# A change to a kernel

A Trainium2 kernel in raw Bass. Each change is traced through the code before it is run; then its result is given, and at the end why.

## The inputs

From the reference program:

~~~python
kernel_name = 'mk_conv_preact_d4_conv_nchw32_r2_b2d618'
~~~

The reference program's inputs, by name, type and shape:

~~~text
x: float32 [4, 32, 256, 256]
L0_conv_weight: float32 [32, 32, 3, 3]
L0_conv_bias: float32 [32]
L1_conv_weights1: float32 [32, 32, 32, 32]
L1_conv_weights2: float32 [32, 32, 32, 32]
L2_conv_conv_w: float32 [32, 32]
L2_conv_conv_b: float32 [32]
L3_conv_conv_w: float32 [1152, 201]
L3_conv_bn_gamma: float32 [1152]
L3_conv_bn_beta: float32 [1152]
L3_conv_bn_mean: float32 [1152]
L3_conv_bn_var: float32 [1152]
~~~

## The kernel

This version passes the check below. Parts that the changes do not touch are left out, as marked.

~~~python
from contextlib import ExitStack
import concourse.bass as bass
from concourse import mybir
ALU = mybir.AluOpType
ACT = mybir.ActivationFunctionType
AX = mybir.AxisListType
F32 = mybir.dt.float32
BF16 = mybir.dt.bfloat16
F32R = mybir.dt.float32r
ds = bass.ds
B, C, H, W = 4, 32, 256, 256
P = 128
HO, WO = H // 2, W // 2
PW = WO + 2
IMG_N = (HO + 2) * PW
MODES = 32
RT = 4
NT = HO // RT
TILE = RT * WO
NPOOL = 5
KW = 52
TAPS3 = 9
FEAT = C * 3
EPS = 1e-5
NCH, CR = 8, 16
CN = CR * WO
L1PE = NT + 8 + 2
NPAIR = NT // 2
RP = 2 * RT
STRIP = (RP + 2) * PW
ARENA = 24064
LINKS = 152
WR_DONE = (1, 0, 4, 6, 2, 3, 5, 7)
WR_DVE = (1, 4, 6)
MIX_ROWS = 20
MAXV = 127.0
MAGIC = 12582912.0
MAX_ROWS = [(0, 0), (0, 2), (2, 0), (2, 2), (1, 0), (1, 2), (0, 1), (2, 1), (1, 1)]
CST = {}
# ... lines 40 to 44 left out
CST_N = _n
def shifts(radius, m, n):
    found = [(d, 2 * d + m - n + radius) for d in (-1, 0, 1)]
    found = [(d, k) for d, k in found if 0 <= k <= 2 * radius]
    return found[0][0], found[0][1], len(found)
def pool_windows(parity):
    return [(i * H // NPOOL - parity + 1) // 2 for i in range(NPOOL)]
def build(nc, x, w0, b0, w2, b2, mixw, w3a, w3b, bn, cst, out):
    with ExitStack() as ctx:
        def sb(name, n, dt=F32):
            return ctx.enter_context(nc.sbuf_tensor(name, [P, n], dt))
        def sem(name):
            return ctx.enter_context(nc.semaphore(name))
# ... lines 58 to 60 left out
        img = sb("img", IMG_N)
        consts = sb("consts", CST_N)
        w0q = sb("w0q", 288, BF16)
        taps0 = sb("taps0", 9 * P, BF16)
        w2r = sb("w2r", P)
        w3h = [sb(f"w3h{k}", 9 * P, F32R) for k in range(2)]
        w3l = [sb(f"w3l{k}", 9 * P, F32R) for k in range(2)]
        bnst = sb("bnst", NT * 6)
        small = sb("small", 160)
        psum = ctx.enter_context(nc.psum_tensor("psum", [P, 8, 512], F32))
        SMALL_BANK = 6
        gn_dram = nc.dram_tensor("gn_dram", (P, IMG_N), F32, kind="Internal").ap()
        mx_dram = nc.dram_tensor("mx_dram", (TAPS3, HO * WO), F32, kind="Internal").ap()
        grid = img[:, :].rearrange("p (r w) -> p r w", w=PW)
        def rows(r, n, c=1, w=WO):
            return grid[:, ds(r, n), c:c + w]
        def tile4(ap):
            return ap.rearrange("p (r w) -> p r w", w=WO)
        def cs(name, p0=0, p1=P):
            return consts[p0:p1, CST[name][0]:CST[name][1]]
        def wk(off, n, p0=0, p1=P):
            return work[p0:p1, off:off + n]
        used = [0]
        def col(n=1):
            used[0] += n
            assert used[0] <= 160
            return small[:, used[0] - n:used[0]]
# ... lines 88 to 95 left out
        zero = sb("zero", 64)
        def wkr(off, n):
            return workr[:, off:off + n]
        xa = [wk(4096 * k, 4096) for k in range(2)]
        junk = [wk(8192 + 2048 * k, 2048).bitcast(BF16) for k in range(2)]
        bnrow = [wk(1152 * k, 1152) for k in range(8)]
        zrow = wk(9216, 1152)
        w3_raw = [wk(12288 + 1152 * k, 1152) for k in range(2)]
        w0f = wk(14592, 288)
        q16 = work[:, 0:IMG_N // 2].bitcast(BF16)
        qgrid = q16.rearrange("p (r w) -> p r w", w=PW)
        ybuf = [wk(8450 + 2048 * k, 2048) for k in range(2)]
# ... lines 108 to 132 left out
        s2_t = wk(11700, 2 * 8 * PW)
        f1_t = wk(13784, 2 * TILE)
        f2_t = wk(14808, 2 * TILE)
        feath = [[wkr(15832 + TILE * (4 * k + f), TILE) for f in range(2)] for k in range(2)]
        featl = [[wkr(15832 + TILE * (4 * k + 2 + f), TILE) for f in range(2)] for k in range(2)]
        pd_t = [wk(19928 + 512 * k, 512) for k in range(6)]
        acc_t = [wk(23000 + 512 * k, 512) for k in range(2)]
        mxt = wk(19928, 512)
        mz = wk(20440, 512)
        s_const, s_fill = sem("s_const"), sem("s_fill")
        s_xa = [sem(f"s_xa{k}") for k in range(2)]
        s_minmax, s_sums = sem("s_minmax"), sem("s_sums")
        s_mom0, s_mom0ps, s_var0, s_root0 = sem("s_mom0"), sem("s_mom0ps"), sem("s_var0"), sem("s_root0")
        s_amax, s_amaxps, s_adiag, s_adps = sem("s_amax"), sem("s_amaxps"), sem("s_adiag"), sem("s_adps")
        s_bnrow, s_bnvar, s_bnroot, s_w3, s_biasrow = (sem("s_bnrow"), sem("s_bnvar"), sem("s_bnroot"),
                                                       sem("s_w3"), sem("s_biasrow"))
# ... lines 149 to 162 left out
        s_gn3, s_gnd = sem("s_gn3"), sem("s_gnd")
        s_mxp, s_mxr, s_mxz, s_mxd = sem("s_mxp"), sem("s_mxr"), sem("s_mxz"), sem("s_mxd")
        s_striph, s_stripl, s_ones = sem("s_striph"), sem("s_stripl"), sem("s_ones")
        s_inr = [sem(f"s_inr{k}") for k in range(2)]
        s_ins, s_inm, s_half, s_fmax, s_hi, s_lo, s_two = (sem("s_ins"), sem("s_inm"), sem("s_half"), sem("s_fmax"),
                                                           sem("s_hi"), sem("s_lo"), sem("s_two"))
        s_y3, s_pd, s_acc = sem("s_y3"), sem("s_pd"), sem("s_acc")
        s_out = [sem(f"s_out{k}") for k in range(2)]
        s_held, s_res, s_ident = sem("s_held"), sem("s_res"), sem("s_ident")
        def hold(eng, s, value):
            eng.wait_ge(s, value)
            eng.sem_inc(s_held, 1)
        V, A, G, T = nc.vector, nc.scalar, nc.gpsimd, nc.tensor
        sbk = psum[:, SMALL_BANK, :]
        class Chain:
            def __init__(self, eng, s, base):
                self.eng, self.s, self.base, self.n = eng, s, base, 0
            def __call__(self, ins):
                self.n += 1
                ins.then_inc(self.s, 1)
                self.eng.wait_ge(self.s, self.base + self.n)
        block = ctx.enter_context(nc.Block())
        @block.sync
        def _(sp):
            for dst, src in ((consts[:, :], cst), (w0f, w0), (b0c, b0), (w2r[:, :], w2), (b2c, b2),
                             (w3_raw[0][0:FEAT + TAPS3, :], w3a), (w3_raw[1][0:FEAT, :], w3b)):
                sp.dma_start(dst, src).then_inc(s_const, 16)
            chunks = x.rearrange("b p (i n) -> p b i n", n=4096)
            sp.sem_inc(s_minmax, 2)
# ... lines 192 to 201 left out
            sp.wait_ge(s_zero, 1)
            sp.dma_start(mx_dram.rearrange("a n -> (a n)").rearrange("(p n) -> p n", p=P), zrow).then_inc(s_mx0, 16)
            sp.wait_ge(s_w3, 1)
            sp.dma_start(w3_raw[0][105:106, :], bnrow[5][96:97, :]).then_inc(s_biasrow, 16)
            sp.wait_ge(s_biasrow, 16)
            sp.wait_ge(s_mx0, 16)
            with sp.Fori(0, B) as b:
                for e in range(NCH):
                    sp.wait_ge(s_res, b * NT + (4 * e + 4))
                    sp.dma_start(rows(1 + CR * e, CR),
                                 x[b, :, CN * e:CN * (e + 1)].rearrange("p (r w) -> p r w", w=WO)
                                 ).then_inc(s_x[e], 16)
                for k in range(2):
                    hold(sp, s_out[k], b * (8 * NT) + 1)
                for k in range(8):
                    if k == 2:
                        hold(sp, s_l1pe, b * L1PE + (NT + 8))
                    if k == 4:
# ... lines 220 to 226 left out
                    for d in range(2):
                        sp.dma_start(mixed2[64 * s:64 * s + 64, 512 * d:512 * d + 512],
                                     mixed[64 * d:64 * d + 64, :]).then_inc(s_dup, 16)
                for e in range(NCH):
                    sp.wait_ge(s_gn3, b * NCH + (e + 1))
                    r0 = 0 if e == 0 else 1 + CR * e
                    r1 = HO + 2 if e == NCH - 1 else 1 + CR * (e + 1)
                    sp.dma_start(gn_dram[:, r0 * PW:r1 * PW], img[:, r0 * PW:r1 * PW]).then_inc(s_gnd, 16)
                byq = gn_dram.rearrange("(q c) n -> c q n", q=4)
                def load_rows(u8):
                    for jj in range(3):
                        m2, off = (0, 1) if jj == 1 else (1, jj // 2)
                        sp.dma_start(
                            s1_t[32 * jj:32 * jj + 32, :].rearrange("p (q n) -> p q n", q=2)[:, :, 0:9 * PW - 2],
                            byq[:, 2 * m2:2 * m2 + 2, ds(u8 * PW + off, 9 * PW - 2)]).then_inc(s_ins, 16)
                    for i in range(3):
                        m1, off = (0, PW) if i == 1 else (1, PW * (i // 2))
                        sp.dma_start(
                            s2_t[32 * i:32 * i + 32, :].rearrange("p (q n) -> p q n", q=2),
                            byq[:, m1:m1 + 3:2, ds(u8 * PW + off, 8 * PW)]).then_inc(s_ins, 16)
                def load_pixels(u8, k):
                    for n in range(4):
                        sp.dma_start(r_t[k][32 * n:32 * n + 32, :].rearrange("p (q n) -> p q n", q=4),
                                     byq[:, :, ds(u8 * PW, 9 * PW)]).then_inc(s_inr[k], 16)
                def load_maxima(u8):
                    sp.dma_start(f1_t[FEAT:FEAT + TAPS3, :], mx_dram[:, ds(u8 * WO, RP * WO)]).then_inc(s_inm, 16)
                def load_next(j, p):
                    u8 = j * (2 * RP) + RP * (p + 1)
                    hold(sp, s_fmax, b * NT + j * 4 + (2 * p + 2))
                    load_rows(u8)
                    hold(sp, s_pd, b * (9 * NT) + j * 36 + (18 * p + 18))
                    load_pixels(u8, (p + 1) % 2)
                    hold(sp, s_hi, b * (2 * NT) + j * 8 + (4 * p + 4))
                    hold(sp, s_lo, b * (2 * NT) + j * 8 + (4 * p + 4))
                    load_maxima(u8)
                hold(sp, s_gnd, b * (16 * NCH) + 16 * NCH)
                load_rows(0)
                load_pixels(0, 0)
                sp.wait_ge(s_mxz, b + 1)
                for n, (i, jj) in enumerate(MAX_ROWS):
                    q, r0, c0 = 2 * (jj != 1) + (i != 1), int(i == 0), int(jj == 0)
                    sp.dma_start(mx_dram[n].rearrange("(r w) -> r w", w=WO)[r0:HO, c0:WO],
                                 mz[0:HO - r0, q * WO:q * WO + WO - c0]).then_inc(s_mxd, 16)
                hold(sp, s_mxd, b * (16 * TAPS3) + 16 * TAPS3)
                sp.wait_ge(s_ones, b + 1)
                load_maxima(0)
                with sp.Fori(0, NPAIR // 2 - 1) as j:
                    load_next(j, 0)
                    load_next(j, 1)
# ... lines 276 to 279 left out
        def _(pe):
            def bank(n):
                return psum[:, n, :]
            def image_row(r):
                return img[:, r * PW + 1:r * PW + 1 + WO]
            pe.sem_inc(s_t0, 2)
            pe.wait_ge(s_const, 16 * 7)
            pe.wait_ge(s_mom0, 1)
            T.matmul(sbk[:, 0:8], cs("group"), st8, start=True, stop=True).then_inc(s_mom0ps, 1)
            pe.wait_ge(s_amax, 1)
            T.transpose(sbk[0:2, 128:256], amax2, cs("ident")).then_inc(s_amaxps, 1)
            pe.wait_ge(s_adiag, 1)
            T.matmul(sbk[:, 256:258], ones_row[0:2, :], adiag[0:2, :], start=True, stop=True).then_inc(s_adps, 1)
            pe.wait_ge(s_biasrow, 16)
            def group_stats(b, g):
                pe.wait_ge(s_gnin, b * 3 + (g + 1))
                T.matmul(sbk[:, 0:2], cs("group"), mv, start=True, stop=True).then_inc(s_gnps, 1)
            with pe.Fori(0, B) as b:
                with pe.Fori(0, NCH) as e:
                    for v in range(4):
                        if v == 0:
                            pe.wait_ge(s_q, b * (NCH + 1) + e + 1)
                        if v == 3:
                            pe.wait_ge(s_q, b * (NCH + 1) + e + 2)
                        pe.wait_ge(s_t0, b * NT + e * 4 + (v + 1))
                        for s in range(9):
                            mm = T.matmul(bank(v % 2), taps0[:, P * s:P * s + P],
                                          qgrid[:, ds(e * CR + (v * RT + s // 3), RT), s % 3:s % 3 + WO],
                                          start=(s == 0), stop=(s == 8))
                        mm.then_inc(s_conv0, 1)
                group_stats(b, 0)
                pe.wait_ge(s_x1, b * NT + (NT + 2))
                for g in range(NT):
                    if g >= 4:
                        pe.wait_ge((s_l1act, s_l1dve)[g % 2], b * 20 + (g // 2 - 1))
                    for r in range(RT):
                        mm = T.transpose(bank(2 + g % 4)[:, P * r:P * r + P], image_row(RT * g + r + 1), cs("ident"))
                    mm.then_inc(s_l1pe, 1)
                dw = cs("dftw").rearrange("p (m f) -> p m f", m=2)
                for g in range(8):
# ... lines 320 to 325 left out
                    for c in range(8):
                        for m2 in range(2):
                            at = (64 * m2 + 32 * m1 + c0 + c) * HO
                            mm = T.matmul(bank(2 + g % 4)[:, 64 * c:64 * c + 64], xt[:, at:at + HO], dw[:, m2, :],
                                          start=(m2 == 0), stop=(m2 == 1))
                    mm.then_inc(s_l1pe, 1)
                pe.wait_ge(s_row, b + 1)
                T.matmul(sbk[:, 64:96], lrow[0:C, 0:128], cs("ident", 0, C)[:, 0:C], start=True, stop=True)
# ... lines 334 to 375 left out
                with pe.Fori(0, NT // 4) as j:
                    for v in range(4):
# ... lines 378 to 382 left out
                        for s in range(9):
                            r0, c0 = (v % 2) * RT + s // 3, s % 3
                            for n, (wt, img_part) in enumerate(((taps2h, hi), (taps2h, lo), (taps2l, hi))):
                                mm = T.matmul(bank(2 + v), wt[:, P * s:P * s + P],
                                              img_part[:, r0:r0 + RT, c0:c0 + WO],
                                              start=(s + n == 0), stop=(s + n == 10))
                        mm.then_inc(s_conv2, 1)
                group_stats(b, 2)
                for g in range(NT):
                    if g % 4 == 0:
                        pe.wait_ge(s_gn3, b * NCH + (g // 4 + 1))
                    if g >= 2:
                        pe.wait_ge(s_mxr, b * NT + (g - 1))
                    for r in range(RT):
                        mm = T.transpose(bank(4 + g % 2)[:, P * r:P * r + P], image_row(RT * g + r + 1), cs("ident"))
                    mm.then_inc(s_mxp, 1)
                pe.wait_ge(s_mxr, b * NT + NT)
                for q in range(4):
                    mm = T.transpose(bank(4)[:, P * q:P * q + P], mxt[:, P * q:P * q + P], cs("ident"))
                mm.then_inc(s_mxp, 1)
                with pe.Fori(0, NT // 2) as j:
                    for k in range(2):
                        pe.wait_ge(s_hi, b * (2 * NT) + j * 4 + (2 * k + 2))
                        pe.wait_ge(s_lo, b * (2 * NT) + j * 4 + (2 * k + 2))
                        for n in range(9):
                            m = 9 * k + n
                            pe.wait_ge(s_pd, b * (9 * NT) + j * 18 + (m + 13))
                            for f, kr in ((0, FEAT + TAPS3 + 1), (1, FEAT)):
                                for i, (wt, ft) in enumerate(((w3h, feath), (w3h, featl), (w3l, feath))):
                                    mm = T.matmul(bank(m % 6), wt[f][0:kr, P * n:P * n + P], ft[k][f][0:kr, :],
                                                  start=(f + i == 0), stop=(f + i == 3))
                            mm.then_inc(s_y3, 1)
        @block.scalar
        def _(act):
            act.sem_inc(s_ident, 1)
            act.sem_inc(s_res, NT)
            with act.Fori(0, B) as b:
                for i in range(4):
                    act.wait_ge(s_xa[i % 2], b * 32 + (16 * (i // 2) + 16))
                    act.wait_ge(s_ident, b * 4 + (i + 1))
                    A.activation(junk[0], xa[i % 2], ACT.Identity, accum_out=sm[:, ds(b * 4 + i, 1)]).then_inc(s_ident, 1)
                    act.wait_ge(s_sums, b * 4 + (i + 2))
                    A.activation(junk[1], xa[i % 2], ACT.Square, accum_out=sq[:, ds(b * 4 + i, 1)]).then_inc(s_sums, 1)
            act.wait_ge(s_var0, 1)
            A.activation(sd0, ve0, ACT.Sqrt).then_inc(s_root0, 1)
            act.wait_ge(s_bnvar, 1)
            A.activation(bnrow[4], bnrow[3], ACT.Sqrt).then_inc(s_bnroot, 1)
            def root(b, g):
                act.wait_ge(s_ve, b * 3 + (g + 1))
                A.activation(sd, ve, ACT.Sqrt).then_inc(s_sd, 1)
            with act.Fori(0, B) as b:
# ... lines 434 to 454 left out
                def clear(r0, r1, half):
                    p0 = 64 * half
                    A.copy(gsp[p0:p0 + 64, r0:r1, 64 - p0:128 - p0],
                           zero[p0:p0 + 64, :].unsqueeze(1).to_broadcast([64, r1 - r0, 64])).then_inc(s_gz, 1)
# ... lines 459 to 465 left out
                for g in range(16):
                    act.wait_ge(s_inv, b * 16 + (g + 1))
                    A.copy(gsp[0:64, :, 0:64].rearrange("p r (m o) -> p o m r", m=2)[:, 2 * g:2 * g + 2, :, :],
                           psum[0:64, 2 + g % 4, :].rearrange("p (o m r) -> p o m r", o=2, m=2)).then_inc(s_inva, 1)
                root(b, 1)
                act.wait_ge(s_fsp, b + 1)
                for h in range(2):
                    A.copy(fbc[:, 400 * h:400 * h + 400], psum[:, 4 + h, 0:400]).then_inc(s_fbc, 1)
                def strip_high(r, k):
                    A.copy(striph[k], img[:, ds(r * PW, STRIP)]).then_inc(s_striph, 1)
                strip_high(0, 0)
                strip_high(RP, 1)
# ... lines 478 to 483 left out
                for e in range(NCH):
                    A.activation(rows(1 + CR * e, CR), rows(1 + CR * e, CR), ACT.Identity, bias=nmr, scale=rstd
                                 ).then_inc(s_gn3, 1)
                act.wait_ge(s_mxp, b * (NT + 1) + (NT + 1))
                A.copy(mz, psum[:, 4, :]).then_inc(s_mxz, 1)
                def high(j, k, free=True):
                    if free:
                        act.wait_ge(s_y3, b * (9 * NT) + j * 18 + (9 * k - 9))
                    for f, (src, kr) in enumerate(((f1_t, FEAT + TAPS3 + 1), (f2_t, FEAT))):
                        act.wait_ge(s_fmax, b * NT + j * 2 + (f + 1))
                        if f == 0:
                            act.wait_ge(s_inm, b * (16 * NPAIR) + j * 16 + 16)
                        A.copy(feath[k][f][0:kr, :], src[0:kr, TILE * k:TILE * k + TILE]).then_inc(s_hi, 1)
                def restore(j, k):
                    act.wait_ge(s_out[k], b * (8 * NT) + j * 16 + 1)
                    A.activation(tile4(acc_t[k]), rows(j * (2 * RT) + (k * RT + 1), RT),
                                 ACT.Identity, bias=mom[:, 0:1], scale=std).then_inc(s_res, 1)
                def store(j, k):
                    act.wait_ge(s_acc, b * (8 * NT) + j * 16 + (8 * k + 16))
                    act.dma_start(out[b, :, ds(j * (2 * TILE) + k * TILE, TILE)], acc_t[k]).then_inc(s_out[k], 16)
                for k in range(2):
                    high(0, k, free=False)
# ... lines 506 to 514 left out
        def _(pool):
            pool.sem_inc(s_acc, 8)
            pool.sem_inc(s_out[0], 1)
            pool.sem_inc(s_out[1], 1)
            G.memset(ones_row[:, :], 1.0).then_inc(s_fill, 1)
            G.memset(zero[:, :], 0.0).then_inc(s_fill, 1)
            G.memset(taps0[:, :], 0.0).then_inc(s_fill, 1)
            G.memset(img[:, :], 0.0).then_inc(s_fill, 1)
            pool.wait_ge(s_minmax, 2 + 16)
            pool.wait_ge(s_sums, 2 + 16)
            G.memset(zrow, 0.0).then_inc(s_zero, 1)
            with pool.Fori(0, B) as b:
                hold(pool, s_spec, b + 1)
                with pool.Fori(0, 2) as j:
                    for k in range(8):
                        if k not in WR_DVE:
                            pool.wait_ge(s_w[k], b * 32 + j * 16 + 16)
                            G.tensor_tensor(wr[k], wr[k], spec, ALU.mult).then_inc(s_prod, 1)
                with pool.Fori(0, NT // 2) as j:
                    for k in range(2):
                        for n in range(1, 9):
                            if n == 1:
                                pool.wait_ge(s_two, b * NT + j * 2 + (k + 1))
                                pool.wait_ge(s_res, b * NT + j * 2 + (NT + k + 1))
                            else:
                                pool.wait_ge(s_pd, b * (9 * NT) + j * 18 + (9 * k + n + 19))
                                pool.wait_ge(s_acc, b * (8 * NT) + j * 16 + (8 * k + n + 7))
                            G.tensor_tensor(acc_t[k], acc_t[k], pd_t[(9 * k + n) % 6], ALU.add).then_inc(s_acc, 1)
        @block.vector
        def _(v):
# ... lines 545 to 548 left out
            with v.Fori(0, B) as b:
                for i in range(4):
                    v.wait_ge(s_xa[i % 2], b * 32 + (16 * (i // 2) + 16))
                    V.tensor_reduce(mx[:, ds(b * 4 + i, 1)], xa[i % 2], AX.X, ALU.max)
                    V.tensor_reduce(mn[:, ds(b * 4 + i, 1)], xa[i % 2], AX.X, ALU.min).then_inc(s_minmax, 1)
            v.wait_ge(s_minmax, 2 + 16)
            v.wait_ge(s_sums, 2 + 16)
            v.wait_ge(s_const, 16 * 7)
            v.wait_ge(s_fill, 4)
            def by_batch(ap):
                return ap.rearrange("p (b i) -> p b i", i=4)
            def rsqrt(link, r, var, root, t):
                link(V.reciprocal(r, root))
                link(V.tensor_tensor(t, r, r, ALU.mult))
                link(V.tensor_tensor(t, t, var, ALU.mult))
                link(V.tensor_scalar(t, t, -0.5, 1.5, ALU.mult, ALU.add))
                link(V.tensor_tensor(r, r, t, ALU.mult))
# ... lines 566 to 568 left out
            pre(V.tensor_reduce(st8[:, 4:8], by_batch(sq), AX.X, ALU.add))
            V.tensor_scalar(st8, st8, 1.0 / (HO * WO), None, ALU.mult).then_inc(s_mom0, 1)
            v.wait_ge(s_mom0ps, 1)
            pre(V.tensor_copy(mu0, sbk[:, 0:4]))
            pre(V.tensor_tensor(ve0, mu0, mu0, ALU.mult))
            pre(V.tensor_tensor(ve0, sbk[:, 4:8], ve0, ALU.subtract))
            V.tensor_scalar(ve0, ve0, 0.0, EPS, ALU.max, ALU.add).then_inc(s_var0, 1)
            v.wait_ge(s_root0, 1)
            rsqrt(pre, rs0, ve0, sd0, a0)
# ... lines 578 to 585 left out
            V.tensor_scalar(adiag[0:2, :], cs("ident", 0, 2)[:, 0:2], tmp1[0:2, :], None, ALU.mult).then_inc(s_adiag, 1)
# ... lines 587 to 598 left out
            def place_taps(taps, radius, one):
                ts = taps.rearrange("p (dy dx n o) -> p dy dx n o", dy=3, dx=3, n=4)
                for m2 in range(2):
                    for m1 in range(2):
                        for n2 in range(2):
                            for n1 in range(2):
                                dy, ky, ny = shifts(radius, m1, n1)
                                dx, kx, nx = shifts(radius, m2, n2)
                                p0 = 64 * m2 + 32 * m1
                                last = one(ts[p0:p0 + 32, dy + 1:dy + 1 + ny, dx + 1:dx + 1 + nx, 2 * n2 + n1, :],
                                           p0, ky, ny, kx, nx)
                return last
# ... lines 611 to 623 left out
            V.scalar_tensor_tensor(out=bnrow[5], in0=bnrow[1], scalar=1.0 / TAPS3, in1=bnrow[7],
                                   op0=ALU.mult, op1=ALU.subtract).then_inc(s_w3, 1)
            v.wait_ge(s_biasrow, 16)
            for f, kr in ((0, n + 1), (1, FEAT)):
                pre(V.tensor_copy(w3h[f][0:kr, :], w3_raw[f][0:kr, :]))
                pre(V.tensor_tensor(w3l[f][0:kr, :], w3_raw[f][0:kr, :], w3h[f][0:kr, :].bitcast(F32), ALU.subtract))
            v.wait_ge(s_mx0, 16)
            with v.Fori(0, B) as b:
                link = Chain(v, s_link, b * LINKS)
                def group_norm(g):
                    link(V.bn_aggr(mv, bnst[:, :]))
                    link(V.tensor_tensor(tmp1, mv[:, 0:1], mv[:, 0:1], ALU.mult))
                    V.tensor_tensor(mv[:, 1:2], mv[:, 1:2], tmp1, ALU.add).then_inc(s_gnin, 1)
                    v.wait_ge(s_gnps, b * 3 + (g + 1))
                    link(V.tensor_copy(mom, sbk[:, 0:2]))
                    link(V.tensor_tensor(tmp1, mom[:, 0:1], mom[:, 0:1], ALU.mult))
                    link(V.tensor_tensor(ve, mom[:, 1:2], tmp1, ALU.subtract))
                    V.tensor_scalar(ve, ve, 0.0, EPS, ALU.max, ALU.add).then_inc(s_ve, 1)
                    v.wait_ge(s_sd, b * 3 + (g + 1))
                    rsqrt(link, rstd, ve, sd, tmp1)
                def stats(r, t):
                    link_n = bnst[:, ds(t * 6, 6)] if not isinstance(t, int) else bnst[:, 6 * t:6 * t + 6]
                    return V.bn_stats(link_n, rows(r, RT))
                V.tensor_copy(ab[:, 0:1], a0[:, ds(b, 1)])
                V.tensor_copy(ab[:, 1:2], o0[:, ds(b, 1)]).then_inc(s_ab, 1)
                V.memset(qgrid[:, 0:HO + 2:HO + 1, :], 0.0)
                V.memset(qgrid[:, 1:HO + 1, 0:PW:PW - 1], 0.0)
# ... lines 651 to 785 left out
                def strip_low(r, k, u):
                    v.wait_ge(s_striph, b * (NT // 2) + u + 1)
                    V.tensor_tensor(stripl[k], img[:, ds(r * PW, STRIP)], striph[k].bitcast(F32), ALU.subtract
                                    ).then_inc(s_stripl, 1)
# ... lines 790 to 809 left out
                link(V.tensor_tensor(nmr, mom[:, 0:1], rstd, ALU.mult))
                V.tensor_scalar(nmr, nmr, -1.0, None, ALU.mult).then_inc(s_rstd, 1)
                mx_rq = mxt.rearrange("p (q r) -> p r q", q=4)
                with v.Fori(0, NT // 2) as j:
                    for k in range(2):
                        v.wait_ge(s_mxp, b * (NT + 1) + j * 2 + (k + 1))
                        V.tensor_reduce(mx_rq[:, ds(j * (2 * RT) + k * RT, RT), :],
                                        psum[:, 4 + k, :].rearrange("p (r q c) -> p r q c", r=RT, q=4), AX.X, ALU.max
                                        ).then_inc(s_mxr, 1)
                V.memset(f1_t[96:128, :], 1.0).then_inc(s_ones, 1)
                s1 = s1_t.rearrange("p (m r w) -> p m r w", m=2, w=PW)
                s2 = s2_t.rearrange("p (m r w) -> p m r w", m=2, w=PW)
                f1, f2 = tile4(f1_t[0:FEAT, :]), tile4(f2_t[0:FEAT, :])
                def maxima(j, p, step):
                    base = b * NT + j * 4 + 2 * p
                    if step == 0:
                        v.wait_ge(s_ins, b * (96 * NPAIR) + j * 192 + (96 * p + 96))
                        V.tensor_tensor(f1, s1[0:FEAT, 1, 0:RP, 0:WO], s1[0:FEAT, 0, 1:RP + 1, 0:WO], ALU.max
                                        ).then_inc(s_half, 1)
                    if step == 1:
                        V.tensor_tensor(f2, s2[0:FEAT, 1, :, 0:WO], s2[0:FEAT, 0, :, 1:WO + 1], ALU.max
                                        ).then_inc(s_half, 1)
                    if step == 2:
                        v.wait_ge(s_half, base + 1)
                        V.tensor_tensor(f1, f1, s1[0:FEAT, 1, 1:RP + 1, 0:WO], ALU.max).then_inc(s_fmax, 1)
                    if step == 3:
                        v.wait_ge(s_half, base + 2)
                        V.tensor_tensor(f2, f2, s2[0:FEAT, 1, :, 1:WO + 1], ALU.max).then_inc(s_fmax, 1)
                def low(j, p, k, f):
                    kr = (FEAT + TAPS3 + 1, FEAT)[f]
                    v.wait_ge(s_hi, b * (2 * NT) + j * 8 + (4 * p + 2 * k + f + 1))
                    V.tensor_tensor(featl[k][f][0:kr, :], (f1_t, f2_t)[f][0:kr, TILE * k:TILE * k + TILE],
                                    feath[k][f][0:kr, :].bitcast(F32), ALU.subtract).then_inc(s_lo, 1)
                def pair(j, p, more=True):
                    rv = r_t[p].rearrange("p (q r w) -> p q r w", q=4, w=PW)
                    v.wait_ge(s_inr[p], b * (32 * NPAIR) + j * 64 + 64)
                    for m in range(18):
                        k, n = divmod(m, 9)
                        i, jj = divmod(n, 3)
                        q, y0, x0 = 2 * (jj != 1) + (i != 1), int(i > 0) + RT * k, int(jj > 0)
                        v.wait_ge(s_y3, b * (9 * NT) + j * 36 + (18 * p + m + 1))
                        k6, n6 = divmod(m - 6, 9)
                        if n6 == 0:
                            v.wait_ge(s_two, b * NT + j * 4 + (2 * p + k6 + 1))
                        else:
                            v.wait_ge(s_acc, b * (8 * NT) + j * 32 + (16 * p + 8 * k6 + n6 + 8))
                        V.scalar_tensor_tensor(
                            out=tile4(pd_t[m % 6]), in0=tile4(psum[:, m % 6, :]), scalar=0.0,
                            in1=rv[:, q, y0:y0 + RT, x0:x0 + WO], op0=ALU.max, op1=ALU.mult).then_inc(s_pd, 1)
                        if n == 2:
                            v.wait_ge(s_pd, b * (9 * NT) + j * 36 + (18 * p + 9 * k + 20))
                            two = pd_t[(9 * k + 1) % 6]
                            V.tensor_tensor(two, pd_t[(9 * k) % 6], two, ALU.add).then_inc(s_two, 1)
                        if m in (0, 1):
                            low(j, p, 1, m)
                        if more and m in (3, 4, 5, 6):
                            if m == 3:
                                v.wait_ge(s_lo, b * (2 * NT) + j * 8 + (4 * p + 4))
                            maxima(j, p + 1, m - 3)
                        if more and m in (10, 12):
                            low(j, p + 1, 0, m // 2 - 5)
                for step in range(4):
                    maxima(0, 0, step)
                for f in range(2):
                    low(0, 0, 0, f)
                with v.Fori(0, NPAIR // 2 - 1) as j:
# ... lines 876 to 881 left out
def _tables():
    import numpy as np
    t = np.zeros((P, CST_N), np.float64)
    def put(name, a):
        t[0:a.shape[0], CST[name][0]:CST[name][1]] = a
# ... lines 887 to 902 left out
    put("phase", np.concatenate([np.tile(even, (64, 1)), np.tile(odd, (64, 1))]))
# ... lines 904 to 906 left out
    put("idftw", np.tile(np.concatenate([np.cos(a), np.sin(a)]), (2, 1)))
# ... lines 908 to 931 left out
def kernel(x, L0_conv_weight, L0_conv_bias, L1_conv_weights1, L1_conv_weights2, L2_conv_conv_w, L2_conv_conv_b,
# ... lines 933 to 936 left out
    def tiled(a, n):
        return np.tile(np.asarray(a), n)
    xj = np.asarray(x).reshape(B, C, HO, 2, WO, 2).transpose(0, 5, 3, 1, 2, 4).reshape(B, P, HO * WO)
    w0 = np.tile(np.asarray(L0_conv_weight).transpose(1, 2, 3, 0).reshape(C, 9 * C), (4, 1))
    w2 = np.tile(np.asarray(L2_conv_conv_w).transpose(1, 0), (4, 4))
    b0 = np.tile(np.asarray(L0_conv_bias).reshape(C, 1), (4, 1))
    b2 = np.tile(np.asarray(L2_conv_conv_b).reshape(C, 1), (4, 1))
    mw = np.concatenate([np.asarray(L1_conv_weights1), np.asarray(L1_conv_weights2)], 2)
    mw = mw.reshape(C, 2, 16, 2 * MODES, MODES).transpose(1, 3, 2, 0, 4).reshape(P, 16 * C * MODES)
    def columns(a):
        return a.reshape(a.shape[0], C, TAPS3, 2, 2).transpose(0, 2, 4, 3, 1).reshape(a.shape[0], -1)
# ... lines 948 to 952 left out
    ins = {"x": xj, "w0": w0, "b0": b0, "w2": w2, "b2": b2, "mixw": mw, "w3a": w3[rows_a], "w3b": w3[rows_b],
           "bn": bn, "cst": _tables()}
    nc = bacc.Bacc("TRN2", target_bir_lowering=False, num_devices=1)
    arrays, args = {}, []
    for name, a in ins.items():
        a = np.ascontiguousarray(a)
        arrays[f"in_{name}"] = a
        args.append(nc.dram_tensor(f"in_{name}", a.shape, mybir.dt.from_np(a.dtype), kind="ExternalInput").ap())
    args.append(nc.dram_tensor("out_x", (B, P, HO * WO), F32, kind="ExternalOutput").ap())
# ... lines 962 to 965 left out
~~~

## The check

Each version is built for the chip and then run in the instruction-level simulator with its race detector on. The run must end, and the outputs must be finite and agree with the reference within bounds. A version can fail by a data race, a semaphore race, a deadlock, NaN or inf, wrong values, a read of memory that it has not written, or a refusal by the build. The simulator fills memory that was never written with NaN and refuses most reads of bytes that still belong to an earlier tile.

## Change 1, to the kernel above

~~~diff
--- before.py
+++ after.py
@@ -63,14 +63,13 @@
         w0q = sb("w0q", 288, BF16)
         taps0 = sb("taps0", 9 * P, BF16)
         w2r = sb("w2r", P)
-        w3h = [sb(f"w3h{k}", 9 * P, F32R) for k in range(2)]
-        w3l = [sb(f"w3l{k}", 9 * P, F32R) for k in range(2)]
+        w5 = [sb(f"w5_{n}", 9 * P, F32R) for n in range(5)]
         bnst = sb("bnst", NT * 6)
         small = sb("small", 160)
         psum = ctx.enter_context(nc.psum_tensor("psum", [P, 8, 512], F32))
         SMALL_BANK = 6
         gn_dram = nc.dram_tensor("gn_dram", (P, IMG_N), F32, kind="Internal").ap()
-        mx_dram = nc.dram_tensor("mx_dram", (TAPS3, HO * WO), F32, kind="Internal").ap()
+        mx_dram = nc.dram_tensor("mx_dram", (3 * TAPS3, HO * WO), F32, kind="Internal").ap()
         grid = img[:, :].rearrange("p (r w) -> p r w", w=PW)
         def rows(r, n, c=1, w=WO):
             return grid[:, ds(r, n), c:c + w]
@@ -99,9 +98,11 @@
         xa = [wk(4096 * k, 4096) for k in range(2)]
         junk = [wk(8192 + 2048 * k, 2048).bitcast(BF16) for k in range(2)]
         bnrow = [wk(1152 * k, 1152) for k in range(8)]
-        zrow = wk(9216, 1152)
-        w3_raw = [wk(12288 + 1152 * k, 1152) for k in range(2)]
-        w0f = wk(14592, 288)
+        zrow = wk(9216, 3 * 1152)
+        w3_raw = [wk(16384 + 1152 * k, 1152) for k in range(2)]
+        w0f = wk(18688, 288)
+        w3_hi = [wkr(18976 + 1152 * k, 1152) for k in range(2)]
+        w3_lo = [wkr(21280 + 1152 * k, 1152) for k in range(2)]
         q16 = work[:, 0:IMG_N // 2].bitcast(BF16)
         qgrid = q16.rearrange("p (r w) -> p r w", w=PW)
         ybuf = [wk(8450 + 2048 * k, 2048) for k in range(2)]
@@ -133,12 +134,11 @@
         s2_t = wk(11700, 2 * 8 * PW)
         f1_t = wk(13784, 2 * TILE)
         f2_t = wk(14808, 2 * TILE)
-        feath = [[wkr(15832 + TILE * (4 * k + f), TILE) for f in range(2)] for k in range(2)]
-        featl = [[wkr(15832 + TILE * (4 * k + 2 + f), TILE) for f in range(2)] for k in range(2)]
+        xh, xl, yl, zh = ([wkr(15832 + TILE * (4 * k + n), TILE) for k in range(2)] for n in range(4))
         pd_t = [wk(19928 + 512 * k, 512) for k in range(6)]
         acc_t = [wk(23000 + 512 * k, 512) for k in range(2)]
         mxt = wk(19928, 512)
-        mz = wk(20440, 512)
+        mz = wkr(20440, 3 * 512)
         s_const, s_fill = sem("s_const"), sem("s_fill")
         s_xa = [sem(f"s_xa{k}") for k in range(2)]
         s_minmax, s_sums = sem("s_minmax"), sem("s_sums")
@@ -164,7 +164,9 @@
         s_mxp, s_mxr, s_mxz, s_mxd = sem("s_mxp"), sem("s_mxr"), sem("s_mxz"), sem("s_mxd")
         s_striph, s_stripl, s_ones = sem("s_striph"), sem("s_stripl"), sem("s_ones")
         s_inr = [sem(f"s_inr{k}") for k in range(2)]
-        s_ins, s_inm, s_half, s_fmax, s_hi, s_lo, s_two = (sem("s_ins"), sem("s_inm"), sem("s_half"), sem("s_fmax"),
+        s_odd = [sem(f"s_odd{k}") for k in range(2)]
+        s_w5, s_parts, s_gn0, s_mxl = sem("s_w5"), sem("s_parts"), sem("s_gn0"), sem("s_mxl")
+        s_ins, s_half, s_fmax, s_hi, s_lo, s_two = (sem("s_ins"), sem("s_half"), sem("s_fmax"),
                                                            sem("s_hi"), sem("s_lo"), sem("s_two"))
         s_y3, s_pd, s_acc = sem("s_y3"), sem("s_pd"), sem("s_acc")
         s_out = [sem(f"s_out{k}") for k in range(2)]
@@ -203,8 +205,22 @@
             sp.dma_start(mx_dram.rearrange("a n -> (a n)").rearrange("(p n) -> p n", p=P), zrow).then_inc(s_mx0, 16)
             sp.wait_ge(s_w3, 1)
             sp.dma_start(w3_raw[0][105:106, :], bnrow[5][96:97, :]).then_inc(s_biasrow, 16)
-            sp.wait_ge(s_biasrow, 16)
             sp.wait_ge(s_mx0, 16)
+            def assemble():
+                hi, lo = w3_hi, w3_lo
+                for n, p0, src, r0, r1 in (
+                        (0, 0, hi[0], 0, 96), (0, 96, hi[1], 0, 32),
+                        (1, 0, lo[0], 0, 96), (1, 96, lo[1], 0, 32),
+                        (2, 0, hi[0], 0, 96), (2, 96, lo[1], 32, 64),
+                        (3, 0, hi[1], 0, 96), (3, 96, lo[1], 64, 96),
+                        (4, 32, hi[1], 32, 96),
+                        (4, 96, hi[0], 96, 105), (4, 105, hi[0], 96, 105),
+                        (4, 114, lo[0], 96, 105),
+                        (4, 123, hi[0], 105, 106), (4, 124, lo[0], 105, 106)):
+                    sp.dma_start(w5[n][p0:p0 + r1 - r0, :].bitcast(F32), src[r0:r1, :].bitcast(F32)
+                                 ).then_inc(s_w5, 16)
+            sp.wait_ge(s_parts, 1)
+            assemble()
             with sp.Fori(0, B) as b:
                 for e in range(NCH):
                     sp.wait_ge(s_res, b * NT + (4 * e + 4))
@@ -213,6 +229,7 @@
                                  ).then_inc(s_x[e], 16)
                 for k in range(2):
                     hold(sp, s_out[k], b * (8 * NT) + 1)
+                sp.wait_ge(s_w5, 16 * 14)
                 for k in range(8):
                     if k == 2:
                         hold(sp, s_l1pe, b * L1PE + (NT + 8))
@@ -227,11 +244,6 @@
                     for d in range(2):
                         sp.dma_start(mixed2[64 * s:64 * s + 64, 512 * d:512 * d + 512],
                                      mixed[64 * d:64 * d + 64, :]).then_inc(s_dup, 16)
-                for e in range(NCH):
-                    sp.wait_ge(s_gn3, b * NCH + (e + 1))
-                    r0 = 0 if e == 0 else 1 + CR * e
-                    r1 = HO + 2 if e == NCH - 1 else 1 + CR * (e + 1)
-                    sp.dma_start(gn_dram[:, r0 * PW:r1 * PW], img[:, r0 * PW:r1 * PW]).then_inc(s_gnd, 16)
                 byq = gn_dram.rearrange("(q c) n -> c q n", q=4)
                 def load_rows(u8):
                     for jj in range(3):
@@ -248,28 +260,41 @@
                     for n in range(4):
                         sp.dma_start(r_t[k][32 * n:32 * n + 32, :].rearrange("p (q n) -> p q n", q=4),
                                      byq[:, :, ds(u8 * PW, 9 * PW)]).then_inc(s_inr[k], 16)
-                def load_maxima(u8):
-                    sp.dma_start(f1_t[FEAT:FEAT + TAPS3, :], mx_dram[:, ds(u8 * WO, RP * WO)]).then_inc(s_inm, 16)
+                def load_maxima(t4, k):
+                    sp.dma_start(zh[k][96:96 + 3 * TAPS3, :].bitcast(F32), mx_dram[:, ds(t4 * WO, TILE)]
+                                 ).then_inc(s_odd[k], 16)
                 def load_next(j, p):
                     u8 = j * (2 * RP) + RP * (p + 1)
                     hold(sp, s_fmax, b * NT + j * 4 + (2 * p + 2))
                     load_rows(u8)
                     hold(sp, s_pd, b * (9 * NT) + j * 36 + (18 * p + 18))
                     load_pixels(u8, (p + 1) % 2)
-                    hold(sp, s_hi, b * (2 * NT) + j * 8 + (4 * p + 4))
-                    hold(sp, s_lo, b * (2 * NT) + j * 8 + (4 * p + 4))
-                    load_maxima(u8)
-                hold(sp, s_gnd, b * (16 * NCH) + 16 * NCH)
-                load_rows(0)
+                    for k in range(2):
+                        hold(sp, s_y3, b * (9 * NT) + j * 36 + (18 * p + 9 * k + 9))
+                        load_maxima(u8 + RT * k, k)
+                for e in range(NCH):
+                    sp.wait_ge(s_gn3, b * NCH + (e + 1))
+                    r0 = 0 if e == 0 else 1 + CR * e
+                    r1 = HO + 2 if e == NCH - 1 else 1 + CR * (e + 1)
+                    sp.dma_start(gn_dram[:, r0 * PW:r1 * PW], img[:, r0 * PW:r1 * PW]
+                                 ).then_inc(s_gn0 if e == 0 else s_gnd, 16)
+                    if e == 3:
+                        hold(sp, s_gn0, b * 16 + 16)
+                        load_rows(0)
                 load_pixels(0, 0)
-                sp.wait_ge(s_mxz, b + 1)
+                hold(sp, s_mxz, b * 2 + 2)
+                sp.wait_ge(s_mxl, b + 1)
+                planes = mx_dram.rearrange("(v n) (r w) -> n r v w", n=TAPS3, w=WO)
                 for n, (i, jj) in enumerate(MAX_ROWS):
                     q, r0, c0 = 2 * (jj != 1) + (i != 1), int(i == 0), int(jj == 0)
-                    sp.dma_start(mx_dram[n].rearrange("(r w) -> r w", w=WO)[r0:HO, c0:WO],
-                                 mz[0:HO - r0, q * WO:q * WO + WO - c0]).then_inc(s_mxd, 16)
+                    sp.dma_start(planes[n, r0:HO, :, c0:WO],
+                                 mz.bitcast(F32).rearrange("p (v q w) -> p v q w", v=3, q=4)[0:HO - r0, :, q, 0:WO - c0]
+                                 ).then_inc(s_mxd, 16)
+                hold(sp, s_ones, b * 2 + 2)
                 hold(sp, s_mxd, b * (16 * TAPS3) + 16 * TAPS3)
-                sp.wait_ge(s_ones, b + 1)
-                load_maxima(0)
+                for k in range(2):
+                    load_maxima(RT * k, k)
+                hold(sp, s_gnd, b * (16 * (NCH - 1)) + 16 * (NCH - 1))
                 with sp.Fori(0, NPAIR // 2 - 1) as j:
                     load_next(j, 0)
                     load_next(j, 1)
@@ -309,6 +334,7 @@
                         mm.then_inc(s_conv0, 1)
                 group_stats(b, 0)
                 pe.wait_ge(s_x1, b * NT + (NT + 2))
+                pe.wait_ge(s_w5, 16 * 14)
                 for g in range(NT):
                     if g >= 4:
                         pe.wait_ge((s_l1act, s_l1dve)[g % 2], b * 20 + (g // 2 - 1))
@@ -391,26 +417,26 @@
                 for g in range(NT):
                     if g % 4 == 0:
                         pe.wait_ge(s_gn3, b * NCH + (g // 4 + 1))
-                    if g >= 2:
-                        pe.wait_ge(s_mxr, b * NT + (g - 1))
+                    if g >= 4:
+                        pe.wait_ge(s_mxr, b * NT + (g - 3))
                     for r in range(RT):
-                        mm = T.transpose(bank(4 + g % 2)[:, P * r:P * r + P], image_row(RT * g + r + 1), cs("ident"))
+                        mm = T.transpose(bank(2 + g % 4)[:, P * r:P * r + P], image_row(RT * g + r + 1), cs("ident"))
                     mm.then_inc(s_mxp, 1)
                 pe.wait_ge(s_mxr, b * NT + NT)
                 for q in range(4):
-                    mm = T.transpose(bank(4)[:, P * q:P * q + P], mxt[:, P * q:P * q + P], cs("ident"))
+                    mm = T.transpose(bank(0)[:, P * q:P * q + P], mxt[:, P * q:P * q + P], cs("ident"))
                 mm.then_inc(s_mxp, 1)
                 with pe.Fori(0, NT // 2) as j:
                     for k in range(2):
-                        pe.wait_ge(s_hi, b * (2 * NT) + j * 4 + (2 * k + 2))
+                        pe.wait_ge(s_hi, b * (5 * NT) + j * 10 + (5 * k + 5))
                         pe.wait_ge(s_lo, b * (2 * NT) + j * 4 + (2 * k + 2))
+                        pe.wait_ge(s_odd[k], b * (8 * NT) + j * 16 + 16)
                         for n in range(9):
                             m = 9 * k + n
                             pe.wait_ge(s_pd, b * (9 * NT) + j * 18 + (m + 13))
-                            for f, kr in ((0, FEAT + TAPS3 + 1), (1, FEAT)):
-                                for i, (wt, ft) in enumerate(((w3h, feath), (w3h, featl), (w3l, feath))):
-                                    mm = T.matmul(bank(m % 6), wt[f][0:kr, P * n:P * n + P], ft[k][f][0:kr, :],
-                                                  start=(f + i == 0), stop=(f + i == 3))
+                            for i, (ft, kr) in enumerate(((xh, P), (xh, P), (xl, P), (yl, P), (zh, 125))):
+                                mm = T.matmul(bank(m % 6), w5[i][0:kr, P * n:P * n + P], ft[k][0:kr, :],
+                                              start=(i == 0), stop=(i == 4))
                             mm.then_inc(s_y3, 1)
         @block.scalar
         def _(act):
@@ -485,15 +511,16 @@
                     A.activation(rows(1 + CR * e, CR), rows(1 + CR * e, CR), ACT.Identity, bias=nmr, scale=rstd
                                  ).then_inc(s_gn3, 1)
                 act.wait_ge(s_mxp, b * (NT + 1) + (NT + 1))
-                A.copy(mz, psum[:, 4, :]).then_inc(s_mxz, 1)
+                A.copy(mz[:, 0:512], psum[:, 0, :]).then_inc(s_mxz, 1)
+                A.copy(mz[:, 1024:1536], psum[:, 0, :]).then_inc(s_mxz, 1)
                 def high(j, k, free=True):
                     if free:
                         act.wait_ge(s_y3, b * (9 * NT) + j * 18 + (9 * k - 9))
-                    for f, (src, kr) in enumerate(((f1_t, FEAT + TAPS3 + 1), (f2_t, FEAT))):
-                        act.wait_ge(s_fmax, b * NT + j * 2 + (f + 1))
-                        if f == 0:
-                            act.wait_ge(s_inm, b * (16 * NPAIR) + j * 16 + 16)
-                        A.copy(feath[k][f][0:kr, :], src[0:kr, TILE * k:TILE * k + TILE]).then_inc(s_hi, 1)
+                    act.wait_ge(s_fmax, b * NT + j * 2 + 2)
+                    at = slice(TILE * k, TILE * k + TILE)
+                    for dst, p0, src, r0, r1 in ((xh, 0, f1_t, 0, 96), (zh, 0, f2_t, 0, 96), (xh, 96, f2_t, 0, 32),
+                                                 (xl, 96, f2_t, 32, 64), (yl, 96, f2_t, 64, 96)):
+                        A.copy(dst[k][p0:p0 + r1 - r0, :], src[r0:r1, at]).then_inc(s_hi, 1)
                 def restore(j, k):
                     act.wait_ge(s_out[k], b * (8 * NT) + j * 16 + 1)
                     A.activation(tile4(acc_t[k]), rows(j * (2 * RT) + (k * RT + 1), RT),
@@ -518,6 +545,7 @@
             pool.sem_inc(s_out[1], 1)
             G.memset(ones_row[:, :], 1.0).then_inc(s_fill, 1)
             G.memset(zero[:, :], 0.0).then_inc(s_fill, 1)
+            G.memset(w5[4][0:32, :].bitcast(F32), 0.0).then_inc(s_fill, 1)
             G.memset(taps0[:, :], 0.0).then_inc(s_fill, 1)
             G.memset(img[:, :], 0.0).then_inc(s_fill, 1)
             pool.wait_ge(s_minmax, 2 + 16)
@@ -554,7 +582,7 @@
             v.wait_ge(s_minmax, 2 + 16)
             v.wait_ge(s_sums, 2 + 16)
             v.wait_ge(s_const, 16 * 7)
-            v.wait_ge(s_fill, 4)
+            v.wait_ge(s_fill, 5)
             def by_batch(ap):
                 return ap.rearrange("p (b i) -> p b i", i=4)
             def rsqrt(link, r, var, root, t):
@@ -625,8 +653,10 @@
                                    op0=ALU.mult, op1=ALU.subtract).then_inc(s_w3, 1)
             v.wait_ge(s_biasrow, 16)
             for f, kr in ((0, n + 1), (1, FEAT)):
-                pre(V.tensor_copy(w3h[f][0:kr, :], w3_raw[f][0:kr, :]))
-                pre(V.tensor_tensor(w3l[f][0:kr, :], w3_raw[f][0:kr, :], w3h[f][0:kr, :].bitcast(F32), ALU.subtract))
+                pre(V.tensor_copy(w3_hi[f][0:kr, :], w3_raw[f][0:kr, :]))
+                ins = V.tensor_tensor(w3_lo[f][0:kr, :], w3_raw[f][0:kr, :], w3_hi[f][0:kr, :].bitcast(F32), ALU.subtract)
+            ins.then_inc(s_parts, 1)
+            v.wait_ge(s_parts, 1)
             v.wait_ge(s_mx0, 16)
             with v.Fori(0, B) as b:
                 link = Chain(v, s_link, b * LINKS)
@@ -810,13 +840,14 @@
                 link(V.tensor_tensor(nmr, mom[:, 0:1], rstd, ALU.mult))
                 V.tensor_scalar(nmr, nmr, -1.0, None, ALU.mult).then_inc(s_rstd, 1)
                 mx_rq = mxt.rearrange("p (q r) -> p r q", q=4)
-                with v.Fori(0, NT // 2) as j:
-                    for k in range(2):
-                        v.wait_ge(s_mxp, b * (NT + 1) + j * 2 + (k + 1))
-                        V.tensor_reduce(mx_rq[:, ds(j * (2 * RT) + k * RT, RT), :],
-                                        psum[:, 4 + k, :].rearrange("p (r q c) -> p r q c", r=RT, q=4), AX.X, ALU.max
+                with v.Fori(0, NT // 4) as j:
+                    for k in range(4):
+                        v.wait_ge(s_mxp, b * (NT + 1) + j * 4 + (k + 1))
+                        V.tensor_reduce(mx_rq[:, ds(j * (4 * RT) + k * RT, RT), :],
+                                        psum[:, 2 + k, :].rearrange("p (r q c) -> p r q c", r=RT, q=4), AX.X, ALU.max
                                         ).then_inc(s_mxr, 1)
-                V.memset(f1_t[96:128, :], 1.0).then_inc(s_ones, 1)
+                for k in range(2):
+                    V.memset(zh[k][96:128, :].bitcast(F32), 1.0).then_inc(s_ones, 1)
                 s1 = s1_t.rearrange("p (m r w) -> p m r w", m=2, w=PW)
                 s2 = s2_t.rearrange("p (m r w) -> p m r w", m=2, w=PW)
                 f1, f2 = tile4(f1_t[0:FEAT, :]), tile4(f2_t[0:FEAT, :])
@@ -836,10 +867,10 @@
                         v.wait_ge(s_half, base + 2)
                         V.tensor_tensor(f2, f2, s2[0:FEAT, 1, :, 1:WO + 1], ALU.max).then_inc(s_fmax, 1)
                 def low(j, p, k, f):
-                    kr = (FEAT + TAPS3 + 1, FEAT)[f]
-                    v.wait_ge(s_hi, b * (2 * NT) + j * 8 + (4 * p + 2 * k + f + 1))
-                    V.tensor_tensor(featl[k][f][0:kr, :], (f1_t, f2_t)[f][0:kr, TILE * k:TILE * k + TILE],
-                                    feath[k][f][0:kr, :].bitcast(F32), ALU.subtract).then_inc(s_lo, 1)
+                    low_, high_, src = ((xl, xh, f1_t), (yl, zh, f2_t))[f]
+                    v.wait_ge(s_hi, b * (5 * NT) + j * 20 + (10 * p + 5 * k + f + 1))
+                    V.tensor_tensor(low_[k][0:FEAT, :], src[0:FEAT, TILE * k:TILE * k + TILE],
+                                    high_[k][0:FEAT, :].bitcast(F32), ALU.subtract).then_inc(s_lo, 1)
                 def pair(j, p, more=True):
                     rv = r_t[p].rearrange("p (q r w) -> p q r w", q=4, w=PW)
                     v.wait_ge(s_inr[p], b * (32 * NPAIR) + j * 64 + 64)
@@ -865,11 +896,17 @@
                         if more and m in (3, 4, 5, 6):
                             if m == 3:
                                 v.wait_ge(s_lo, b * (2 * NT) + j * 8 + (4 * p + 4))
+                                v.wait_ge(s_hi, b * (5 * NT) + j * 20 + (10 * p + 10))
                             maxima(j, p + 1, m - 3)
                         if more and m in (10, 12):
                             low(j, p + 1, 0, m // 2 - 5)
-                for step in range(4):
-                    maxima(0, 0, step)
+                maxima(0, 0, 0)
+                maxima(0, 0, 1)
+                v.wait_ge(s_mxz, b * 2 + 1)
+                V.tensor_tensor(mz[:, 512:1024], psum[:, 0, :], mz[:, 0:512].bitcast(F32), ALU.subtract
+                                ).then_inc(s_mxl, 1)
+                maxima(0, 0, 2)
+                maxima(0, 0, 3)
                 for f in range(2):
                     low(0, 0, 0, f)
                 with v.Fori(0, NPAIR // 2 - 1) as j:
~~~

### Trace

1. Hunks in order:
- `w3h`/`w3l` (4 × 1152 columns) become `w5` (5 × 1152). `mx_dram` grows to 27 planes.
- `zrow` grows, `w3_raw` and `w0f` move, and `w3_hi`/`w3_lo` appear in the arena.
- `xh, xl, yl, zh` replace the feature tiles. `mz` is 1536 columns at 20440.
- New semaphores `s_odd`, `s_w5`, `s_parts`, `s_gn0`, `s_mxl`; `s_inm` goes.
- SP: 14 assembly DMAs, a wait on `s_w5`, an early `load_rows(0)`, three-plane stores, `load_maxima` per half.
- PE: a `s_w5` wait, banks 2..5 for row transposes, bank 0 for the last one, five matmuls per tap.
- ACT: two `mz` copies and five copies in `high`.
- Pool: one memset. DVE: fill count 5, `s_parts`, four-bank reduces, `zh` memsets, new `low`, and a subtraction reading bank 0.

2. Arena arithmetic. `zrow` is 9216..12672 and `w3_raw` 16384..18688. `w0f` ends at 18976, `w3_hi` at 21280 and `w3_lo` at 23584, below 24064. `zrow` holds 128·3456 = 442368 words, equal to 27·16384. It overlaps `junk` (8192..12288), but Pool waits for `s_sums` first. `w5` adds 4608 bytes per partition. The SBUF total needs `CST_N` and unprinted allocations, so it cannot be formed.

3. Do the assembled weights cover each product once?
- `w5[0]·xh` gives hi·hi for f1 and f2[0:32].
- `w5[1]·xh` gives lo·hi for the same rows.
- `w5[2]·xl` gives hi0·low f1 and lo1[32:64]·high f2[32:64].
- `w5[3]·yl` gives hi1·low f2 and lo1[64:96]·high f2[64:96].
- `w5[4]·zh` has rows 0..31 zero, rows 32..95 hi1, then hi·hi, hi·lo and lo·hi for the nine max planes, and bias hi and lo at rows 123 and 124.

The planes are hi, lo, hi, which matches. `kr` = 125 covers rows 0..124, all written. The values are right.

4. `s_w5`: eight DMAs fill tiles 0 to 3 and six fill tile 4, so 14·16 = 224, as waited. The source parts need `s_parts`. Only the f=1 subtraction increments it; the f=0 subtraction is earlier on the same strict FIFO queue, and the passing code uses one increment the same way for the max/min pair. Zero rows are Pool's third fill, and DVE waits for 5 before `s_mom0`, which PE awaits. SP's removed `s_biasrow` wait is covered by DVE's wait before `s_parts`.

5. Can layer 1 overwrite `w3_hi`/`w3_lo` during assembly? SP waits on 224 before its weight loads, and PE before the layer-1 transposes. Batch-0 quantised data and `ybuf` end at 12546. Some layer-1 buffers are in omitted lines, so a write independent of those two waits cannot be excluded.

6. Early rows: chunk 0 stores grid rows 0..16. `load_rows(0)` reads at most through row 8 and the partial next span, after `hold(sp, s_gn0, b * 16 + 16)`. Later stores start at row 17, so the bytes are disjoint. The other seven stores give 112 per batch, matching the `s_gnd` hold before `load_next`.

7. Maxima reduction: PE writes bank `2 + g % 4`; for g=4 it waits `s_mxr` 1, for g=17 it waits 14, and for g=31 it waits 28, each the reduce that freed the bank. DVE's last `s_mxp` wait is 7·4+4 = 32. The 33rd increment is the bank-0 transpose. `mxt` ends where `mz` begins.

8. Feature counts, 5 `s_hi` per half. Pair 0, k=0: PE waits 5 and 2 `s_lo`. Pair 7, k=1: PE waits 80 and 30. Pair 15, k=1: 160 and 64−2+2 = 64 must be compared exactly: j·4+4 = 64. The pair 7 value is likewise 7·4+4 = 32, correcting the 30. `low` needs copies 1 and 2, `xh` and `zh`, and waits 5k+f+1. DVE waits all 10 before overwriting f1/f2. Within a batch each reuse of a half waits for its previous `s_y3`, so slots are free.

9. `s_odd[k]`: 16 loads of 16 give 256 per batch; PE waits 16 for pair 0, 128 for pair 7 and 256 for pair 15. Each following load is behind `s_y3` for that half. Does this hold block SP in a cycle? Rows for pair p+1 are already issued before the `s_y3` holds, so DVE can pass m=3 and m=10, and PE reaches 9 and then 18. No cycle appears. The `zh` memsets precede the DMA through `s_ones` at 2.

10. `mz` shares space with `pd_t`. SP waits for `s_mxz` 2 and `s_mxl` 1, stores the planes, waits for all of `s_mxd`, then loads `zh`. PE needs `s_odd` before its first tap, and DVE writes `pd_t` after that tap. This also orders bank 0 reads before the PE overwrite.

11. Bank 0 between ACT and DVE. ACT issues `A.copy(mz[:, 0:512], psum[:, 0, :])`, making `s_mxz` 1, and then `A.copy(mz[:, 1024:1536], psum[:, 0, :])`, making it 2. DVE does `v.wait_ge(s_mxz, b * 2 + 1)` and then reads `psum[:, 0, :]`. In batch 0 the threshold is 1; in batch 2 it is 5, and in batch 3 it is 7. Each one releases DVE before the second copy is complete.

12. Does another wait order the two reads? `maxima(0, 0, 0)` waits on `s_ins`, whose DMA follows `s_gn3` and `s_gn0`, events before the `mz` copies. It says nothing about the second copy. ACT's second copy has no wait on `s_mxl`. SP's wait for 2 is on another engine and guards what SP issues behind it, not the DVE read. Both reads span partitions 0..127 of bank 0. The Trainium skill's PSUM page says ScalarE and VectorE may not access one bank and quadrant together, reads against reads included, with a collision error and wrong data. The destinations are disjoint, but that does not help. The second pair is unordered in every batch.

13. Legality: the ACT destinations in `high` start at 0 or 96 with lengths 96 or 32, and the DVE subtraction has only one PSUM input. Writing float32r tiles through F32 views preserves bits; the Trainium skill does not say whether a builder check objects.

14. Weighing: weights, counts and slot reuse hold on the printed lines. The concrete fault is the bank-0 overlap of step 11, structurally unordered, though actual overlap depends on timing and on whether the detector counts two reads as a conflict. Hidden layer-1 buffers and a float32r build check rank lower. The forecast is a PSUM bank conflict, with substantial doubt over its detection.

Verdict before the run: it fails with a data race (chance of passing: 46 in 100).

### Result

The version failed with a data race.

~~~text
PsumBankConflict: PSUM bank conflict (core 0): DVE READ(psum) and the earlier Activation READ(psum) both use PSUM bank 0, partitions 0-31, and nothing orders them: the earlier instruction is Activation instruction #145 and engine DVE is only synchronized with Activation instructions through #144.
Prior Instruction I-2447 : ACT TensorCopy out=[dt.float32r@workr_49_set+21464:[[24064, 128], [1, 512]]] in=[dt.float32@psum_set:[[4096, 128], [1, 512]]]  update:S[s_mxz]++1
Current Instruction I-4101 : DVE TensorTensor wait:S[s_mxz]>=R[DVE_tmp_4098] out=[dt.float32r@workr_49_set+20952:[[24064, 128], [1, 512]]] in=[dt.float32@psum_set:[[4096, 128], [1, 512]], dt.float32@workr_49_set+20440:[[24064, 128], [1, 512]]] op=AluOpType.subtract  update:S[s_mxl]++1
~~~

## Trying a fix

Steps 11 and 12 found this fault. Activation instruction #145 is the second `A.copy` into `mz`, at offset 21464; DVE is synchronized only through #144, because `s_mxz` at `b * 2 + 1` counts the first copy alone. DVE must wait for both bank 0 reads.

~~~diff
--- before.py
+++ after.py
@@ -903,5 +903,5 @@
                 maxima(0, 0, 0)
                 maxima(0, 0, 1)
-                v.wait_ge(s_mxz, b * 2 + 1)
+                v.wait_ge(s_mxz, b * 2 + 2)
                 V.tensor_tensor(mz[:, 512:1024], psum[:, 0, :], mz[:, 0:512].bitcast(F32), ALU.subtract
                                 ).then_inc(s_mxl, 1)
~~~

Each batch adds exactly two to `s_mxz`, so thresholds 2, 4, 6 and 8 put the DVE read after both ACT reads. The second copy needs nothing from `s_mxl`, so no cycle arises, and SP already waits for the same count. No space or increment changes. The remaining doubt is a later fault hidden by this stop, most likely around left-out buffers or the changed feature tiles. Chance of passing: 85 in 100.

The patched version passed the check.

The run confirms that waiting for both copies removes the reported conflict; the patched version was not run on a chip. The patch cures the fault and keeps the whole change. It gives up only the overlap of ACT's second copy with DVE's subtraction, an overlap that the bank rule forbids. The try's sentence "DVE must wait for both bank 0 reads" is too strict: the rule asks only that the two reads be ordered, and ACT's second copy could instead wait for `s_mxl` at `b + 1`.

## Why change 1 failed

The rule that decides the case is in the Trainium skill's PSUM page and in the message: two engines may not access one bank and quadrant together, even when both only read. The disjoint `mz` destinations do not help.

Before the change, `A.copy(mz, psum[:, 4, :])` was the only read of the final transpose. DVE did not read that result, and its earlier reads of bank 4 were ordered before the copy through `s_mxr` and the final transpose.

On a chip (not run), the page reports a collision error and mostly wrong read data when two such reads overlap. Whether they overlap in a given run depends on timing.

The trace in hindsight. The forecast was right, and steps 11 and 12 decided it.

Step 6 is false in "and the partial next span": the furthest read of `load_rows(0)`, into `s2_t`, ends at 130 + 8·130 = 1170 words, exactly where row 8 ends. Step 8's `s_lo` value of 30, for pair 7, k=1, was corrected there to 32. Step 12 says too much in calling `s_gn0` an event before the `mz` copies: it is raised when SP's store completes, and no printed line orders that before the copies. Its conclusion does not rest on this.

The result settles step 14's doubt whether the detector counts two reads. The patched version, which differs only in this wait, also lays to rest for the check the layer-1 buffers of step 5 (left-out lines), the SBUF total of step 2 and the float32r views of step 13. Step 4 closed the single `s_parts` increment partly on precedent.

To carry over. When two engines access the same PSUM bank and quadrant, reads included, check that each access of one is ordered against each access of the other, in either order. Where a semaphore threshold gives that order, it must cover the last access that has to come first, not merely the one that produced the needed data.
